# Gated cross-attention with residual, then a multi-layer gated feed-forward network

A Trainium2 kernel in raw Bass, and a series of changes to it. Each change is traced through the code, then its result is given.

The kernel handles eight blocks of 256 tokens, each normalised with `bn_stats` on VectorE and a power on GPSIMD, transposed on TensorE, scored against context features, gated by a gelu and weighed back into the residual. Blocks 0 and 1 form a prologue with its own assignment of banks: block 0 runs in halves through `piece(j)` and `carried(j)`, and block 1's scores go to `P[0]` while its other results use `P[3]`. `layer1` then runs matmul groups through a turn of six PSUM banks, with ScalarE applying silu and VectorE multiplying into `H`. Later layers use operand rings `TH` and `TL` of eight slots and weight buffers `WR` and `WB` of three slots. Each engine has its own queue and only semaphore waits order the engines; a flag in `ft` selects a plain recomputation at the end.

## The inputs

The reference program's inputs, by name, type and shape:

~~~text
x: float32 [8, 256, 256]
ctx_1024: float32 [8, 120, 256]
L0_ffn_w1_w: float32 [1024, 256]
L0_ffn_w1_s: float32 [1024]
L0_ffn_w2_w: float32 [1024, 256]
L0_ffn_w2_s: float32 [1024]
L0_ffn_h1_w: float32 [1024, 1024]
L0_ffn_h1_s: float32 [1024]
L0_ffn_h2_w: float32 [1024, 1024]
L0_ffn_h2_s: float32 [1024]
L0_ffn_w3_w: float32 [256, 1024]
L0_ffn_w3_s: float32 [256]
~~~

## The kernel

This version passes the check below. Parts that the changes do not touch are left out, as marked.

~~~python
import concourse.bass as bass
from concourse import mybir
from contextlib import ExitStack
NB = 8
TB = 256
D = 256
S = 120
F = 1024
NT = 4
TT = 512
NC = 2
EPS = 1e-5
NP = 7
ORDER = {0: (0, 5, 1, 2, 3, 4, 6), 1: (0, 1, 2, 3, 4, 5, 6)}
FRESH = {0: (0, 1), 1: (0, 1, 5)}
BLOCK = {0: 0, 5: 1, 6: 3}
STORED = {2: 0, 3: 1, 4: 2, 1: 3}
FILLED = {(0, 0): 0, (0, 1): 28, (0, 2): 56, (1, 0): 72, (1, 1): 100, (1, 2): 128, (2, 0): 144}
ENTRIES = {(0, 0): 0, (0, 1): 7, (0, 2): 14, (1, 0): 15, (1, 1): 22, (1, 2): 29}
RING = 8
WRING = 3
SMALL = 1.0 / 32
GUARDS = 6
TURN = ((4, 5, 6, 7, 0, 1), (6, 7, 0, 1, 4, 5))
TURN0 = (6, 7, 0, 1, 4, 5)
FIRST = (0, 1, 4, 5)
SETS = ((6, 7, 0, 1), (2, 3, 4, 5))
SPIN = (13, 1)
def xattn_ffn(nc, x, ctx_tok, ctx_feat, w12, h1, h2, w3, cols, s3, out):
    f32, f32r, u16, i32 = mybir.dt.float32, mybir.dt.float32r, mybir.dt.uint16, mybir.dt.int32
    bf16, f16 = mybir.dt.bfloat16, mybir.dt.float16
    ALU, ACT = mybir.AluOpType, mybir.ActivationFunctionType
    AX = mybir.AxisListType
    ctx = ExitStack()
    with ctx:
        def sb(name, shape, dt, where=ctx):
            return where.enter_context(nc.sbuf_tensor(name, shape, dt))
        def sem(name):
            return ctx.enter_context(nc.semaphore(name))
# ... lines 40 to 52 left out
        with early:
# ... lines 54 to 65 left out
            ghh = sb("ghh", [S, TB], f32, early)
            gX = sb("gX", [128, 2, TB], f32, early)
            gSL = sb("gSL", [128, TB], f32, early)
            gA = sb("gA", [128, 8, TB], f32, early)
            gB = sb("gB", [128, 8, TB], f32, early)
            gy = sb("gy", [128, 2, D], f32, early)
            gz = sb("gz", [128, 1], f32, early)
        xs = sb("xs", [128, 16, D], f32)
        H = [sb("H0", [128, 8, 2, TT], f32), sb("H1", [128, 8, 2, TT], f32)]
        TH = sb("TH", [128, RING, TT], f16)
        TL = sb("TL", [128, RING, TT], f32r)
        WR = [sb(f"WR{i}", [128, 4 * 512], f32r) for i in range(WRING)]
        WB = [sb(f"WB{i}", [128, 4 * 512], bf16) for i in range(WRING)]
        W12 = sb("W12", [128, 2, 2, 2, 512], f32r)
        X = sb("X", [128, 2, 2, 2, TT], f32r)
        SLY = sb("SLY", [128, 4, TT], f32)
        SL, Y = SLY[:, 0:2, :], SLY[:, 2:4, :]
# ... lines 83 to 91 left out
        wS = {n: nc.dram_tensor(f"blocks_{n}", [len(STORED), 128, 4, 512], bf16, kind="Internal").ap() for n in ("h1", "h2")}
        P = [ctx.enter_context(nc.psum_tensor(f"P{i}", [128, 512], f32)) for i in range(8)]
# ... lines 94 to 127 left out
        g_xt, g_s, g_gl, g_h, g_o, g_x2 = (sem(f"g_{n}") for n in ("xt", "s", "gl", "h", "o", "x2"))
        g_m, g_sl, g_A, g_B, g_C, g_m3, g_y, g_y2 = (sem(f"g_{n}") for n in ("m", "sl", "A", "B", "C", "m3", "y", "y2"))
        x_v = x.rearrange("(b p j) d -> b p j d", j=2, p=128)
        out_v = out.rearrange("(b p j) d -> b p j d", j=2, p=128)
        def side(b):
            return P[2 + b % 2]
        def scored(b):
            return (P[0] if b == 1 else side(b))[0:S, 0:TB]
        def piece(j):
            return P[(2, 5)[j]]
        def carried(j):
            return P[(1, 4)[j]][:, 0:D]
        def half_done(eng, j, early, n, late):
            if j == 0:
                eng.wait_ge(early, n)
            else:
                eng.wait_ge(late, 1)
        def gate_no(t, m, p=1):
            return 8 * p + m if t == 0 else 8 + 8 * t + m
        def bank1(t, i, p=1):
            return P[(TURN0 if (t, p) == (0, 0) else TURN[t % 2])[i % 6]]
        def tokens1(t, p):
            return slice(p * TB, (p + 1) * TB) if t == 0 else slice(0, TT)
        LOWER_FIRST = {(0, 2), (0, 4)} | {(1, p) for p in (0, 2, 4, 6)}
        def nth(L, s):
            return ORDER[L].index(s)
        def fill(c, L, s, kk):
            return FILLED[c, L] + 4 * nth(L, s) + kk
        def fill4(c, half, k):
            return FILLED[c, 2] + 8 * (1 - half) + k
        def source(c, L):
            return H[(c + L) % 2]
        def target(c, L):
            return H[(c + L + 1) % 2]
        def layer_no(c, L):
            return 2 * c + L
# ... lines 164 to 167 left out
        def entry(c, L, s):
            return ENTRIES[c, L] + nth(L, s)
        def product_done(eng, c, L, s, m):
            if m < 3:
                eng.wait_ge(s_p, 3 * (7 * layer_no(c, L) + nth(L, s)) + m + 1)
            else:
                eng.wait_ge(s_th if (L, s) in LOWER_FIRST else s_tf, fill(c, L, s, 3) + 1)
        def consumed(eng, t, i, p=1):
            eng.wait_ge((s_sl, s_g)[i % 2], gate_no(t, i // 2, p) + 1)
        def consumed_last(eng, t, n):
            consumed(eng, t, max(i for i in range(16) if TURN[t % 2][i % 6] == n))
        KEPT = {0: 0, 1: 4, 2: 8}
        ADDED = {(0, 0): 0, (0, 1): 8, (1, 0): 20, (1, 1): 28}
        TOTAL = {(0, 1): 0, (1, 1): 4, (0, 0): 8}
        def kept(eng, c, L, s, m):
            eng.wait_ge(s_sn, 12 * layer_no(c, L) + KEPT[s] + m + 1)
        def added(eng, c, L, blk, m):
            eng.wait_ge(s_cd, ADDED[c, L] + TOTAL[blk] + m + 1)
        MADE = 1
# ... lines 187 to 191 left out
        def upper_weights_in(eng, r):
            eng.wait_ge(s_wb[r % WRING], 16 * (r // WRING + 1))
        GELU = ({(0, 0): 0, (0, 1): 4, (1, 1): 8, (1, 0): 12}, {(0, 1): 0, (1, 1): 4, (0, 0): 8, (1, 0): 12})
        def gelu_done(eng, c, L, k, half):
            eng.wait_ge(s_ge, 16 * (2 * c + L) + GELU[L][k // 4, half] + k % 4 + 1)
# ... lines 197 to 201 left out
        PLAIN = {0: (0, 0), 3: (1, 1), 5: (1, 0)}
        SUMS = {1: ((0, 1), (0, 0), (0, 0), 0), 2: ((1, 1), (0, 0), (0, 0), 4), 6: ((1, 0), (0, 0), (0, 0), 8),
                4: ((1, 1), (0, 1), (0, 1), 12)}
        def tile(buf, block, kk):
            return buf[:, 4 * block[0] + kk, block[1], :]
        PAIRS = ((0, 0), (0, 1), (1, 1), (1, 0))
        def raw(p):
            L, a = PAIRS[p]
            return H[L][:, 4 * a:4 * a + 4, 1, :].bitcast(bf16)
        def raw_left(eng, p):
            eng.wait_ge(s_S[p], 16)
        def operand(c, L, s, kk):
            return tile(source(c, L), PLAIN[s] if s in PLAIN else SUMS[s][2], kk)
        TESTS = 22
        BESIDE = {(0, 0, 6): (0, 1), (0, 1, 0): (2,), (0, 1, 1): (3,), (0, 1, 2): (4,), (0, 1, 3): (5,),
# ... lines 217 to 220 left out
        def beside(c, L, s):
            return BESIDE.get((c, L, s), ())
# ... lines 223 to 246 left out
        def _(eng):
            def load_x(b):
                eng.dma_start(xs[:, 2 * b:2 * b + 2, :], x_v[b]).then_inc(s_x[b], 16)
            def load_cf(t):
                if t >= 2:
                    eng.wait_ge(s_s, 2 * (t - 1))
                eng.dma_start(cf[:, t % 2, :, :, :], ctx_feat[:, t, :, :, :]).then_inc(s_cf[t], 16)
            def load_ct(t):
                if t >= 2:
                    eng.wait_ge(s_o, 2 * (t - 1))
                eng.dma_start(ct[:, t % 2, :, :], ctx_tok[:, 2 * t:2 * t + 2, :]).then_inc(s_ct[t], 16)
# ... lines 258 to 262 left out
            def load_check(i):
                if i in (0, 1, 13, 14):
                    eng.wait_ge(s_g, gate_no(1 if i < 2 else 3, 7) + 1)
                elif i in (9, 10):
                    eng.wait_ge(s_s, 8)
                elif i < 13:
                    eng.wait_ge(s_fl, i - 1)
# ... lines 270 to 279 left out
            for j in range(2):
                eng.dma_start(xs[:, j, :], x_v[0, :, j, :]).then_inc(s_x0[j], 16)
            eng.dma_start(cf[:, 0, 0, :, :], ctx_feat[:, 0, 0, :, :]).then_inc(e_cf, 16)
            load_x(1)
            eng.dma_start(ct[:, 0, 0, :], ctx_tok[:, 0, :]).then_inc(e_ct, 16)
            eng.dma_start(cf[:, 0, 1, :, :], ctx_feat[:, 0, 1, :, :]).then_inc(s_cf[0], 16)
            eng.dma_start(ct[:, 0, 1, :], ctx_tok[:, 1, :]).then_inc(s_ct[0], 16)
            load_x(2)
            eng.dma_start(sc[:, :], cols).then_inc(s_sc, 16)
            eng.wait_ge(s_w12[0], 16)
            load_x(3)
            eng.wait_ge(s_w12[1], 16)
            load_cf(1)
            load_ct(1)
            for p in range(4):
                sums_out(p)
            load_check(0)
            load_check(1)
# ... lines 298 to 308 left out
            for q in range(4):
                eng.wait_ge(s_y2, q + 1)
                b = (2, 3, 0, 1)[q]
                eng.dma_start(out_v[b], xs[:, 2 * b:2 * b + 2, :]).then_inc(s_out, 16)
            for i in range(9, TESTS):
                load_check(i)
            for q in range(2):
                eng.wait_ge(s_y2, 4 + q + 1)
                eng.dma_start(out_v[6 + q], xs[:, 12 + 2 * q:14 + 2 * q, :]).then_inc(s_out, 16)
            for j in range(4):
                eng.wait_ge(s_y2, 6 + j + 1)
                eng.dma_start(out_v[4 + j // 2, :, j % 2, :], xs[:, 8 + j, :]).then_inc(s_out, 16)
            eng.wait_ge(s_ft, 1)
            v = eng.value_load(ft[0:1, 0:1].bitcast(i32))
            with eng.If(v != 0):
                eng.wait_ge(s_out, 16 * (NB + 2))
                for v_, n in enumerate(("w1", "w2")):
                    for i in range(2):
# ... lines 327 to 329 left out
                for b in range(NB):
# ... lines 331 to 336 left out
                    eng.dma_start(out_v[b], gx[:, :, :]).then_inc(g_out, 16)
                eng.wait_ge(g_out, 16 * NB)
            eng.wait_ge(s_out, 16 * (NB + 2))
        @block.gpsimd
        def _(eng):
# ... lines 342 to 348 left out
            def rstd(norm, b):
                eng.wait_ge(s_mv[norm], b + 1)
                eng.tensor_tensor(rs[:, norm, b % 4, :], mv[:, norm, b % 4, :, 1], mhalf[:, :], ALU.pow).then_inc(s_rs[norm], 1)
            def rstd_half(norm, j):
                half_done(eng, j, e_mv, norm + 1, s_mv[norm])
                eng.tensor_tensor(rs[:, norm, 0, j:j + 1], mv[:, norm, 0, j, 1:2], mhalf[:, 0:1],
                                  ALU.pow).then_inc(e_rs if j == 0 else s_rs[norm], 1)
            def load_w12(i):
                eng.dma_start(W12[:, i, :, :, :], w12[:, i, :, :, :]).then_inc(s_w12[i], 16)
            def place(r):
                return WR[r % WRING][:, :]
            def upper_place(r):
                return WB[r % WRING][:, :]
# ... lines 362 to 365 left out
            def load_upper_block(r, w, blk):
                if r >= WRING:
                    reuse_upper(eng, r - WRING)
                eng.dma_start(upper_place(r).rearrange("p (k o) -> p k o", k=4), w[:, :, blk, :]).then_inc(s_wb[r % WRING], 16)
            def load_w(c, L, s):
                load_upper_block(entry(c, L, s), (h1, h2)[L], BLOCK[s])
                load_block(entry(c, L, s), (h1, h2)[L], BLOCK[s])
# ... lines 373 to 396 left out
            rstd(0, 1)
            eng.wait_ge(s_rs[0], 2)
            eng.wait_ge(s_nm, 1)
            for j in range(2):
                eng.tensor_scalar(xn[0][:, 1, j, :], xs[:, 2 + j, :], nm[:, j:j + 1], rs[:, 0, 1, j:j + 1],
                                  ALU.add, ALU.mult).then_inc(e_xn, 1)
            rstd_half(1, 0)
            rstd_half(1, 1)
            load_w12(1)
            rstd(1, 1)
            load_upper_block(0, h1, BLOCK[0])
            rstd(0, 2)
            load_upper_block(MADE, h1, BLOCK[5])
            load_block(0, h1, BLOCK[0])
            load_raw(0)
# ... lines 412 to 458 left out
        def _(eng):
            def magnitude(i):
                eng.wait_ge(s_chk[i % 4], 16 * (i // 4 + 1))
                eng.activation(tested(i), tested(i), ACT.Abs).then_inc(s_ab, 1)
            def table(func):
                eng.activation(spare[:, :], mhalf[:, :], func)
            def copy_t(b):
                eng.wait_ge(s_tr[0], b + 1)
                if b >= 2:
                    eng.wait_ge(s_s, b - 1)
                eng.activation(xt[:, b % 2, :, :], side(b)[:, :].rearrange("p (c t) -> p c t", c=2),
                               ACT.Copy).then_inc(s_xt, 1)
            def act_s(b):
                eng.wait_ge(s_s, b + 1)
                if b >= 2:
                    eng.wait_ge(s_h, b - 1)
                eng.activation(gl[:, b % 2, :], scored(b), ACT.Gelu_apprx_tanh).then_inc(s_gl, 1)
            def first(b):
                t = b // 2
                eng.wait_ge(s_tr[1], b + 1)
                if t >= 2 and b % 2 == 0:
                    eng.wait_ge(s_mm1, 16 * t)
                eng.activation(X[:, t % 2, 0, :, (b % 2) * TB:(b % 2 + 1) * TB],
                               side(b)[:, :].rearrange("p (c t) -> p c t", c=2), ACT.Copy).then_inc(s_X0, 1)
            def copy_half(j):
                half_done(eng, j, e_tr, 1, s_tr[0])
                eng.activation(xt[:, 0, :, j * 128:(j + 1) * 128], piece(j)[:, 0:TB].rearrange("p (c t) -> p c t", c=2),
                               ACT.Copy).then_inc(e_xt if j == 0 else s_xt, 1)
            def act_half(j):
                half_done(eng, j, e_s, 1, s_s)
                eng.activation(gl[:, 0, j * 128:(j + 1) * 128], piece(j)[0:S, 0:128],
                               ACT.Gelu_apprx_tanh).then_inc(e_gl if j == 0 else s_gl, 1)
            def copy_t_by_chunk():
                eng.wait_ge(s_tr[0], 2)
                for c in range(2):
                    eng.activation(xt[:, 1, c, :], side(1)[:, c * TB:(c + 1) * TB], ACT.Copy).then_inc((e_xt, s_xt)[c], 1)
            def keep_half(j):
                eng.wait_ge(s_xn[1], j + 1)
                eng.activation(xs[:, j, :], carried(j), ACT.Copy).then_inc(s_keep[j], 1)
            def first_half(j):
                half_done(eng, j, e_tr, 2, s_tr[1])
                eng.activation(X[:, 0, 0, :, j * 128:(j + 1) * 128], piece(j)[:, 0:TB].rearrange("p (c t) -> p c t", c=2),
                               ACT.Copy).then_inc(e_X0 if j == 0 else s_X0, 1)
            def silu(t, m, p=1):
                g = gate_no(t, m, p)
                eng.wait_ge(s_mm1, 2 * g + 1)
                if g >= 2:
                    eng.wait_ge(s_g, g - 1)
                if (t, m) == (2, 0):
                    eng.wait_ge(s_fl, 9)
                at = tokens1(t, p)
                eng.activation(SL[:, g % 2, at], bank1(t, 2 * m, p)[:, at], ACT.Silu, scale=sc[:, m:m + 1]).then_inc(s_sl, 1)
            def hi(c, L, s, kk):
                f = fill(c, L, s, kk)
# ... lines 513 to 516 left out
                if f >= RING:
                    eng.wait_ge(s_th, f - RING + 1)
                    eng.wait_ge(s_lo, f - RING + 1)
                eng.activation(TH[:, f % RING, :], operand(c, L, s, kk), ACT.Copy).then_inc(s_hi, 1)
            def hi4(c, half, k):
                f = fill4(c, half, k)
                gelu_done(eng, c, 1, k, half)
                eng.wait_ge(s_th, f - RING + 1)
                eng.wait_ge(s_lo, f - RING + 1)
                eng.activation(TH[:, f % RING, :], target(c, 1)[:, k, half, :], ACT.Copy, scale=SMALL).then_inc(s_hi, 1)
            def make_rounded(half):
                eng.wait_ge(s_wb[MADE], 16)
                at = slice(half * 1024, (half + 1) * 1024)
                eng.activation(WR[MADE][:, at], WB[MADE][:, at], ACT.Copy).then_inc(s_conv, 1)
            def snap(c, L, s, m):
                to = ({0: (1, 0), 1: (1, 1), 2: (0, 1)}, {0: (0, 0), 1: (1, 0), 2: (0, 1)})[L][s]
                product_done(eng, c, L, s, m)
                if (c, L, s) in ((0, 0, 1), (0, 0, 2)):
                    raw_left(eng, s + 1)
                eng.activation(tile(target(c, L), to, m), bank(c, L, s, m)[:, :], ACT.Copy).then_inc(s_sn, 1)
            def put_back(c, m):
                consumed_last(eng, 2 * c + 1, SETS[0][m])
                eng.activation(bank(c, 0, 2, m)[:, :], tile(target(c, 0), (1, 0), m), ACT.Copy).then_inc(s_pre, 1)
            def gelu(c, L, blk, m):
                col = 16 + 8 * L + 4 * blk[0] + m
# ... lines 542 to 617 left out
            def layer1(t):
                for m in range(8 if t == 0 else 0):
                    silu(0, m, 0)
                    if m == 4:
                        first(1)
                    if m == 6:
                        copy_t(2)
                for m in range(8):
                    silu(t, m)
                    if t == 0 and m == 5:
                        copy_t(3)
                    if t == 2 and m in (3, 4):
                        copy_t(3 + m)
                    if t % 2 == 0 and m % 2 == 1:
                        hi(t // 2, 0, 0, m // 2)
                    if t % 2 == 1 and 3 <= m <= 6:
                        hi(t // 2, 0, 1, m - 3)
                    if (t, m) in BESIDE1:
                        magnitude(BESIDE1[t, m])
            table(ACT.Gelu_apprx_tanh)
            copy_half(0)
            copy_half(1)
            act_half(0)
            act_half(1)
            copy_t_by_chunk()
            keep_half(0)
            act_s(1)
            first_half(0)
            first_half(1)
            keep_half(1)
            table(ACT.Silu)
            eng.wait_ge(s_sc, 16)
            layer1(0)
            early_products(0)
            layer1(1)
# ... lines 653 to 675 left out
                    early_products(1)
                    layer1(3)
                    late_products(1)
            eng.wait_ge(s_ft, 1)
            v = eng.value_load(ft[0:1, 0:1].bitcast(i32))
            with eng.If(v != 0):
                with eng.Fori(0, NB) as b:
                    eng.wait_ge(g_tr, 2 * b + 1)
                    eng.activation(gxt[:, :, :], P[0][:, :].rearrange("p (c t) -> p c t", c=2), ACT.Copy).then_inc(g_xt, 1)
                    eng.wait_ge(g_s, b + 1)
                    eng.activation(ggl[:, :], P[1][0:S, 0:TB], ACT.Gelu_apprx_tanh).then_inc(g_gl, 1)
                    eng.wait_ge(g_tr, 2 * b + 2)
                    eng.activation(gX[:, :, :], P[0][:, :].rearrange("p (c t) -> p c t", c=2), ACT.Copy).then_inc(g_xt, 1)
                    for m in range(8):
                        eng.wait_ge(g_m, 24 * b + m + 1)
# ... lines 691 to 697 left out
        def _(eng):
            def stats(norm, b):
                spread(norm, b)
                gather(norm, b)
            def spread(norm, b):
                if norm == 0:
                    eng.wait_ge(s_x[b], 16)
                for j in range(2):
                    eng.bn_stats(st[:, norm, b % 4, j, 0:6], xs[:, 2 * b + j, :]).then_inc(s_st[norm], 1)
            def gather(norm, b):
                eng.wait_ge(s_st[norm], 2 * b + 2)
# ... lines 709 to 711 left out
            def scale(norm, b):
                if b >= 2:
                    eng.wait_ge(s_tr[norm], b - 1)
                eng.wait_ge(s_mv[norm], b + 1)
                eng.wait_ge(s_rs[norm], b + 1)
                for j in range(2):
                    eng.tensor_scalar(xn[norm][:, b % 2, j, :], xs[:, 2 * b + j, :], mv[:, norm, b % 4, j, 0:1],
                                      rs[:, norm, b % 4, j:j + 1], ALU.subtract, ALU.mult).then_inc(s_xn[norm], 1)
            def stats_half(j):
                eng.wait_ge(s_x0[j], 16)
                eng.bn_stats(st[:, 0, 0, j, 0:6], xs[:, j, :]).then_inc(s_st[0], 1)
                eng.wait_ge(s_st[0], j + 1)
                eng.bn_aggr(mv[:, 0, 0, j, :], st[:, 0, 0, j, :]).then_inc(e_mv if j == 0 else s_mv[0], 1)
            def spread_half(j):
                half_done(eng, j, e_o, 1, s_o)
                eng.bn_stats(st[:, 1, 0, j, 0:6], carried(j)).then_inc(s_st[1], 1)
            def gather_half(j):
                eng.wait_ge(s_st[1], j + 1)
                eng.bn_aggr(mv[:, 1, 0, j, :], st[:, 1, 0, j, :]).then_inc(e_mv if j == 0 else s_mv[1], 1)
            def scale_half(norm, j):
                half_done(eng, j, e_mv, norm + 1, s_mv[norm])
                half_done(eng, j, e_rs, norm + 1, s_rs[norm])
                eng.tensor_scalar(xn[norm][:, 0, j, :], carried(j) if norm else xs[:, j, :], mv[:, norm, 0, j, 0:1], rs[:, norm, 0, j:j + 1],
                                  ALU.subtract, ALU.mult).then_inc(s_xn[norm], 1)
            def gate_half(j):
                half_done(eng, j, e_gl, 1, s_gl)
                at = slice(j * 128, (j + 1) * 128)
                eng.tensor_tensor(hh[:, 0, at], piece(j)[0:S, 0:128], gl[:, 0, at],
                                  ALU.mult).then_inc(e_h if j == 0 else s_h, 1)
            def second_half(j):
                half_done(eng, j, e_X0, 1, s_X0)
                at = slice(j * 128, (j + 1) * 128)
                last = eng.tensor_tensor(X[:, 0, 1, :, at], piece(j)[:, 0:TB].rearrange("p (c t) -> p c t", c=2),
                                         X[:, 0, 0, :, at].bitcast(f32), ALU.subtract)
                if j == 1:
                    last.then_inc(s_X1, 1)
            def gate(b):
                eng.wait_ge(s_gl, b + 1)
                if b >= 2:
                    eng.wait_ge(s_o, b - 1)
                eng.tensor_tensor(hh[:, b % 2, :], scored(b), gl[:, b % 2, :], ALU.mult).then_inc(s_h, 1)
            def resid(b):
                add_in(b)
                stats(1, b)
            def add_in(b):
                eng.wait_ge(s_o, b + 1)
                r = xs[:, 2 * b:2 * b + 2, :]
                eng.tensor_tensor(r, side(b)[:, :].rearrange("p (j d) -> p j d", j=2), r, ALU.add).then_inc(s_x2, 1)
                eng.wait_ge(s_x2, b)
            def second(b):
                t = b // 2
                eng.wait_ge(s_X0, b + 1)
                at = slice((b % 2) * TB, (b % 2 + 1) * TB)
                eng.tensor_tensor(X[:, t % 2, 1, :, at], side(b)[:, :].rearrange("p (c t) -> p c t", c=2),
                                  X[:, t % 2, 0, :, at].bitcast(f32), ALU.subtract).then_inc(s_X1, 1)
            def both(t, m, p=1):
                g = gate_no(t, m, p)
                eng.wait_ge(s_mm1, 2 * g + 2)
                eng.wait_ge(s_sl, g + 1)
                if t == 1 and m % 4 == 0:
                    raw_left(eng, m // 4)
                at = tokens1(t, p)
                eng.scalar_tensor_tensor(out=source(t // 2, 0)[:, m, t % 2, at], in0=bank1(t, 2 * m + 1, p)[:, at],
                                         scalar=sc[:, 8 + m:9 + m], in1=SL[:, g % 2, at],
                                         op0=ALU.mult, op1=ALU.mult).then_inc(s_g, 1)
            def add(c, L, s, kk):
                one, two, to, at = SUMS[s]
# ... lines 779 to 800 left out
            def lo4(c, half, k):
# ... lines 802 to 804 left out
                eng.scalar_tensor_tensor(out=TL[:, f % RING, :], in0=target(c, 1)[:, k, half, :], scalar=SMALL,
                                         in1=TH[:, f % RING, :], op0=ALU.mult, op1=ALU.subtract).then_inc(s_lo, 1)
            def guard():
                eng.tensor_tensor(mag[:, 0:8], sc[:, 0:8], sc[:, 8:16], ALU.mult).then_inc(s_q, 1)
                eng.scalar_tensor_tensor(out=mag[:, 8:24], in0=sc[:, 16:32], scalar=-1.0, in1=sc[:, 16:32],
                                         op0=ALU.mult, op1=ALU.max).then_inc(s_qa, 1)
                eng.wait_ge(s_q, 1)
                eng.scalar_tensor_tensor(out=mag[:, 0:8], in0=mag[:, 0:8], scalar=-1.0, in1=mag[:, 0:8],
                                         op0=ALU.mult, op1=ALU.max).then_inc(s_qa, 1)
                eng.wait_ge(s_qa, 2)
                eng.tensor_reduce(most[:, :], mag[:, :].rearrange("p (v m) -> p v m", v=3), AX.X, ALU.max).then_inc(s_most, 1)
# ... lines 816 to 931 left out
            def last(c, half, q):
# ... lines 933 to 944 left out
                eng.scalar_tensor_tensor(out=y, in0=p[:, :].rearrange("p (j d) -> p j d", j=2), scalar=1.0 / SMALL,
                                         in1=s3b[:, :].rearrange("p (j d) -> p j d", j=1).broadcast_to([128, 2, D]),
                                         op0=ALU.mult, op1=ALU.mult).then_inc(s_y, 1)
                eng.wait_ge(s_y, n + 1)
                r = xs[:, 4 * t + 2 * q:4 * t + 2 * q + 2, :]
                eng.tensor_tensor(r, y, r, ALU.add).then_inc(s_y2, 1)
            def final(j):
                eng.wait_ge(s_m4, 3 + j + 1)
                at = slice((j % 2) * D, (j % 2 + 1) * D)
                eng.scalar_tensor_tensor(out=Y[:, j // 2, at], in0=P[(SETS[0] + SETS[1])[2 + j]][:, 0:D], scalar=1.0 / SMALL,
                                         in1=s3b[:, :], op0=ALU.mult, op1=ALU.mult).then_inc(s_y, 1)
                eng.wait_ge(s_y, 6 + j + 1)
                eng.tensor_tensor(xs[:, 8 + j, :], Y[:, j // 2, at], xs[:, 8 + j, :], ALU.add).then_inc(s_y2, 1)
            def layer1(t):
                for m in range(8 if t == 0 else 0):
                    both(0, m, 0)
                    if m == 0:
                        stats(0, 2)
                    if m == 1:
                        scale(1, 1)
                    if m == 2:
                        scale(0, 2)
                    if m == 4:
                        second(1)
                    if m == 7:
                        stats(0, 3)
                for m in range(8):
                    both(t, m)
                    if t == 0 and m == 1:
                        scale(0, 3)
                    if t == 2 and m < 2:
                        scale(0, 6 + m)
                    if t % 2 == 1 and 2 <= m <= 5:
                        add(t // 2, 0, 1, m - 2)
                    if t % 2 == 1 and m >= 4:
                        lo(t // 2, 0, 1, m - 4)
                    if t % 2 == 0 and m in (3, 5, 7):
                        lo(t // 2, 0, 0, m // 2 - 1)
                    if (t, m) in BESIDE1:
                        test(BESIDE1[t, m])
                if t % 2 == 0:
                    lo(t // 2, 0, 0, 3)
# ... lines 987 to 996 left out
            eng.wait_ge(s_mv[0], 2)
            eng.tensor_scalar(nm[:, :], mv[:, 0, 1, :, 0], -1.0, None, ALU.mult).then_inc(s_nm, 1)
            gate_half(0)
            gate_half(1)
            spread_half(0)
            gather_half(0)
            spread_half(1)
            gather_half(1)
            scale_half(1, 0)
            scale_half(1, 1)
            gate(1)
            second_half(0)
            second_half(1)
            add_in(1)
            stats(1, 1)
            eng.wait_ge(s_sc, 16)
            layer1(0)
# ... lines 1014 to 1047 left out
                    eng.tensor_reduce(ft[0:1, 0:1], P[SETS[1][3]][0:1, 0:TESTS + GUARDS], AX.X, ALU.max).then_inc(s_ft, 1)
                    for j in range(4):
                        final(j)
            eng.wait_ge(s_ft, 1)
            v = eng.value_load(ft[0:1, 0:1].bitcast(i32))
            with eng.If(v != 0):
                with eng.Fori(0, NB) as b:
                    eng.wait_ge(g_in, 48 * (b + 1))
                    for norm in range(2):
                        n = 2 * b + norm
                        if norm:
                            eng.wait_ge(g_o, b + 1)
                            eng.tensor_tensor(gx[:, :, :], P[2][:, :].rearrange("p (j d) -> p j d", j=2), gx[:, :, :], ALU.add).then_inc(g_x2, 1)
                            eng.wait_ge(g_x2, b + 1)
                        for j in range(2):
                            eng.bn_stats(gst[:, j, :], gx[:, j, :]).then_inc(g_st, 1)
                        eng.wait_ge(g_st, 2 * n + 2)
                        eng.memset(gz[:, :], 0.0)
                        for j in range(2):
                            agg = eng.bn_aggr(gmv[:, j, :], gst[:, j, :])
                        agg.then_inc(g_mv, 1)
                        eng.wait_ge(g_mv, n + 1)
                        eng.wait_ge(g_rs, n + 1)
                        for j in range(2):
                            eng.tensor_scalar(gxn[:, j, :], gx[:, j, :], gmv[:, j, 0:1], grs[:, j:j + 1],
                                              ALU.subtract, ALU.mult).then_inc(g_xn, 1)
                        if norm == 0:
                            eng.wait_ge(g_gl, b + 1)
                            eng.tensor_tensor(ghh[:, :], P[1][0:S, 0:TB], ggl[:, :], ALU.mult).then_inc(g_h, 1)
                    for m in range(8):
                        eng.wait_ge(g_sl, 8 * b + m + 1)
                        eng.scalar_tensor_tensor(out=gA[:, m, :], in0=P[4][:, 0:TB], scalar=sc[:, 8 + m:9 + m], in1=gSL[:, :],
                                                 op0=ALU.mult, op1=ALU.mult).then_inc(g_A, 1)
                    eng.wait_ge(g_m3, b + 1)
                    for j in range(2):
                        eng.tensor_tensor(gy[:, j, :], P[5][:, j * D:(j + 1) * D], s3b[:, :], ALU.mult).then_inc(g_y, 1)
                    eng.wait_ge(g_y, 2 * b + 2)
                    eng.tensor_tensor(gx[:, :, :], gy[:, :, :], gx[:, :, :], ALU.add).then_inc(g_y2, 1)
        @block.tensor
        def _(eng):
            def turn(norm, b):
                if norm == 0 and b >= 2:
                    eng.wait_ge(s_X1, b - 1)
                if norm == 0 and b in (4, 5):
                    gelu_done(eng, 0, 1, b, 0)
                for j in range(2):
                    if (norm, b) == (0, 1):
                        eng.wait_ge(e_xn, j + 1)
                    else:
                        eng.wait_ge(s_xn[norm], 2 * b + j + (-1 if norm == 0 else 1))
                    for c in range(2):
                        out_ = eng.transpose(side(b)[:, c * TB + j * 128:c * TB + (j + 1) * 128],
                                             xn[norm][:, b % 2, j, c * 128:(c + 1) * 128], ident[:, :])
                out_.then_inc(s_tr[norm], 1)
            def score(b):
                eng.wait_ge(s_cf[b // 2], 16)
                if b != 1:
                    eng.wait_ge(s_xt, b + 1)
                for c in range(2):
                    if b == 1:
                        eng.wait_ge(*((e_xt, 2), (s_xt, 2))[c])
                    out_ = eng.matmul(scored(b), cf[:, (b // 2) % 2, b % 2, c, :], xt[:, b % 2, c, :],
                                      start=(c == 0), stop=(c == 1))
                out_.then_inc(s_s, 1)
            def weigh(b):
                eng.wait_ge(s_ct[b // 2], 16)
                eng.wait_ge(s_h, b + 1)
                for j in range(2):
                    out_ = eng.matmul(side(b)[:, j * D:(j + 1) * D], hh[:, b % 2, j * 128:(j + 1) * 128],
                                      ct[0:S, (b // 2) % 2, b % 2, :], start=True, stop=True)
                out_.then_inc(s_o, 1)
            def first_free(t, i, p=1):
                c = t // 2
                if i >= 6:
                    consumed(eng, t, i - 6, p)
# ... lines 1123 to 1134 left out
            def group(t, i, p=1):
                m, v = divmod(i, 2)
                at = tokens1(t, p)
                for k in range(2):
                    for h in range(2):
                        w = W12[:, m // 4, v, k, (m % 4) * 128:(m % 4 + 1) * 128]
                        out_ = eng.matmul(bank1(t, i, p)[:, at], w, X[:, t % 2, h, k, at],
                                          start=(k == 0 and h == 0), stop=(k == 1 and h == 1))
                return out_
            def bank_free(c, L, s, m):
                if L == 0:
                    if s == 0:
                        consumed_last(eng, 2 * c, FIRST[m])
                    if s == 5:
                        kept(eng, c, 0, 0, m)
                    if s == 1:
                        if m >= 2:
                            consumed_last(eng, 2 * c + 1, SETS[1][m])
                        else:
                            eng.wait_ge(s_X1, 4 * c + 3 + m)
                    if s == 2:
                        eng.wait_ge(s_pre, 4 * c + m + 1)
                    if s == 3:
                        kept(eng, c, 0, 1, m)
                    if s == 4:
                        kept(eng, c, 0, 2, m)
                    if s == 6:
                        added(eng, c, 0, (1, 1), m)
                else:
                    if s == 0:
                        added(eng, c, 0, (0, 1), m)
                    if s == 1:
                        gelu_done(eng, c, 0, 4 + m, 0)
                    if s in (2, 3, 4):
                        kept(eng, c, 1, s - 2, m)
                    if s == 5:
                        added(eng, c, 1, (0, 1), m)
                    if s == 6:
                        added(eng, c, 1, (1, 1), m)
            def product(c, L, s):
                r = entry(c, L, s)
                lower_first = (L, s) in LOWER_FIRST
                def upper(kk, m):
                    at = kk * 512 + m * 128
                    return eng.matmul(bank(c, L, s, m)[:, :], WB[r % WRING][:, at:at + 128], TH[:, fill(c, L, s, kk) % RING, :],
                                      start=(not lower_first and s in FRESH[L] and kk == 0),
                                      stop=(lower_first and kk == 3), skip_group_check=True)
                def lower(kk, m):
                    at = kk * 512 + m * 128
                    return eng.matmul(bank(c, L, s, m)[:, :], WR[r % WRING][:, at:at + 128], TL[:, fill(c, L, s, kk) % RING, :],
                                      start=(lower_first and s in FRESH[L] and kk == 0),
                                      stop=(not lower_first and kk == 3), skip_group_check=True)
                one, two = (lower, upper) if lower_first else (upper, lower)
                ready = (s_lo, s_hi) if lower_first else (s_hi, s_lo)
                used = (s_tf, s_th) if lower_first else (s_th, s_tf)
                if lower_first:
                    weights_in(eng, r)
                else:
                    upper_weights_in(eng, r)
                if (L, s) in ((0, 5), (0, 6)):
                    for m in range(4):
                        for kk in range(4):
                            if m == 0:
                                eng.wait_ge(ready[0], fill(c, L, s, kk) + 1)
                            if kk == 0:
                                bank_free(c, L, s, m)
                            out_ = one(kk, m)
                            if m == 3:
                                out_.then_inc(used[0], 1)
                else:
                    for kk in range(4):
                        eng.wait_ge(ready[0], fill(c, L, s, kk) + 1)
                        for m in (2, 3, 0, 1) if (L, s, kk) == (0, 1, 0) else range(4):
                            if kk == 0:
                                bank_free(c, L, s, m)
                            out_ = one(kk, m)
                        out_.then_inc(used[0], 1)
                if (L, s) == (0, 0):
                    weigh(4 * c + 2)
                    weigh(4 * c + 3)
                if (L, s) == (0, 5):
                    turn(1, 4 * c + 2)
                    turn(1, 4 * c + 3)
                if lower_first:
                    upper_weights_in(eng, r)
                else:
                    weights_in(eng, r)
                for m in range(4):
                    for kk in range(4):
                        if m == 0:
                            eng.wait_ge(ready[1], fill(c, L, s, kk) + 1)
                        out_ = two(kk, m)
                        if m == 3:
                            out_.then_inc(used[1], 1)
                        elif kk == 3:
                            out_.then_inc(s_p, 1)
# ... lines 1231 to 1288 left out
                    weigh(5)
                if (half, k, upper) == (0, 7, True):
                    turn(1, 4)
                    turn(1, 5)
            def layer1(t):
                if t == 0:
                    eng.wait_ge(s_X1, 1)
                    for i in range(16):
                        if i % 8 == 0:
                            eng.wait_ge(s_w12[i // 8], 16)
                        if i in (3, 4):
                            eng.wait_ge(s_keep[i - 3], 1)
                        if i >= 6:
                            consumed(eng, 0, i - 6, 0)
                        group(0, i, 0).then_inc(s_mm1, 1)
                        if i == 9:
                            turn(1, 1)
                        if i == 12:
                            turn(0, 2)
                eng.wait_ge(s_X1, 2 * t + 2)
                for i in range(16):
                    first_free(t, i)
                    group(t, i).then_inc(s_mm1, 1)
                    attend(t, i)
            def carry_half(j):
                eng.wait_ge(s_x0[j], 16)
                eng.matmul(carried(j), ident[:, :], xs[:, j, :], start=True, stop=False)
            def turn_half(norm, j):
                eng.wait_ge(s_xn[norm], j + 1)
                for c in range(2):
                    out_ = eng.transpose(piece(j)[:, c * 128:(c + 1) * 128], xn[norm][:, 0, j, c * 128:(c + 1) * 128], ident[:, :])
                out_.then_inc(e_tr if j == 0 else s_tr[norm], 1)
            def score_half(j):
                eng.wait_ge(e_cf, 16)
                half_done(eng, j, e_xt, 1, s_xt)
                for c in range(2):
                    out_ = eng.matmul(piece(j)[0:S, 0:128], cf[:, 0, 0, c, :], xt[:, 0, c, j * 128:(j + 1) * 128],
                                      start=(c == 0), stop=(c == 1))
                out_.then_inc(e_s if j == 0 else s_s, 1)
            def weigh_half(j):
                eng.wait_ge(e_ct, 16)
# ... lines 1330 to 1342 left out
            weigh_half(0)
            weigh_half(1)
            turn(0, 1)
            score(1)
            turn_half(1, 0)
            turn_half(1, 1)
            weigh(1)
            for c in range(NC):
                layer1(2 * c)
                product(c, 0, 0)
                product(c, 0, 5)
                layer1(2 * c + 1)
                for s in ORDER[0][2:]:
# ... lines 1356 to 1430 left out
_INS = ["x", "ctx_tok", "ctx_feat", "w12", "h1", "h2", "w3", "cols", "s3"]
def kernel(x, ctx_1024, L0_ffn_w1_w, L0_ffn_w1_s, L0_ffn_w2_w, L0_ffn_w2_s, L0_ffn_h1_w, L0_ffn_h1_s,
# ... lines 1433 to 1436 left out
    def by_input(w):
        w = np.asarray(w)
        return w.T.reshape(-1, 128, w.shape[0]).transpose(1, 0, 2)
    def by_block(w):
        w = np.asarray(w).T.reshape(2, 4, 128, 2, 512)
        return w.transpose(2, 1, 3, 0, 4).reshape(128, 4, 4, 512)
# ... lines 1443 to 1456 left out
    for name in _INS:
        a = np.ascontiguousarray(arrays[name])
        given[f"in_{name}"] = a
        args.append(nc.dram_tensor(f"in_{name}", a.shape, mybir.dt.from_np(a.dtype), kind="ExternalInput").ap())
    args.append(nc.dram_tensor("out", (NB * TB, D), mybir.dt.float32, kind="ExternalOutput").ap())
# ... lines 1462 to 1465 left out
~~~

## The check

Each version is built for the chip and then run in the instruction-level simulator with its race detector on. The run must end, and the outputs must be finite and agree with the reference within bounds. A version can fail by a data race (a PSUM bank conflict among them), a semaphore race, a deadlock, NaN or inf, wrong values, a read of memory that it has not written, or a refusal by the build. The simulator fills memory that was never written with NaN and refuses most reads of bytes that still belong to an earlier tile.

## Change 1, to the kernel above

~~~diff
--- before.py
+++ after.py
@@ -284,9 +284,9 @@
             eng.dma_start(ct[:, 0, 0, :], ctx_tok[:, 0, :]).then_inc(e_ct, 16)
             eng.dma_start(cf[:, 0, 1, :, :], ctx_feat[:, 0, 1, :, :]).then_inc(s_cf[0], 16)
             eng.dma_start(ct[:, 0, 1, :], ctx_tok[:, 1, :]).then_inc(s_ct[0], 16)
-            load_x(2)
             eng.dma_start(sc[:, :], cols).then_inc(s_sc, 16)
             eng.wait_ge(s_w12[0], 16)
+            load_x(2)
             load_x(3)
             eng.wait_ge(s_w12[1], 16)
             load_cf(1)
@@ -488,17 +488,17 @@
                 half_done(eng, j, e_s, 1, s_s)
                 eng.activation(gl[:, 0, j * 128:(j + 1) * 128], piece(j)[0:S, 0:128],
                                ACT.Gelu_apprx_tanh).then_inc(e_gl if j == 0 else s_gl, 1)
+            def keep_half(j):
+                eng.wait_ge(s_xn[1], j + 1)
+                eng.activation(xs[:, j, :], carried(j), ACT.Copy).then_inc(s_keep[j], 1)
             def copy_t_by_chunk():
                 eng.wait_ge(s_tr[0], 2)
                 for c in range(2):
                     eng.activation(xt[:, 1, c, :], side(1)[:, c * TB:(c + 1) * TB], ACT.Copy).then_inc((e_xt, s_xt)[c], 1)
-            def keep_half(j):
-                eng.wait_ge(s_xn[1], j + 1)
-                eng.activation(xs[:, j, :], carried(j), ACT.Copy).then_inc(s_keep[j], 1)
-            def first_half(j):
-                half_done(eng, j, e_tr, 2, s_tr[1])
-                eng.activation(X[:, 0, 0, :, j * 128:(j + 1) * 128], piece(j)[:, 0:TB].rearrange("p (c t) -> p c t", c=2),
-                               ACT.Copy).then_inc(e_X0 if j == 0 else s_X0, 1)
+            def first_half_1():
+                eng.wait_ge(s_tr[1], 1)
+                eng.activation(X[:, 0, 0, :, 128:256], piece(1)[:, 0:TB].rearrange("p (c t) -> p c t", c=2),
+                               ACT.Copy).then_inc(s_X0, 1)
             def silu(t, m, p=1):
                 g = gate_no(t, m, p)
                 eng.wait_ge(s_mm1, 2 * g + 1)
@@ -642,8 +642,7 @@
             copy_t_by_chunk()
             keep_half(0)
             act_s(1)
-            first_half(0)
-            first_half(1)
+            first_half_1()
             keep_half(1)
             table(ACT.Silu)
             eng.wait_ge(s_sc, 16)
@@ -738,6 +737,9 @@
                 at = slice(j * 128, (j + 1) * 128)
                 eng.tensor_tensor(hh[:, 0, at], piece(j)[0:S, 0:128], gl[:, 0, at],
                                   ALU.mult).then_inc(e_h if j == 0 else s_h, 1)
+            def first_half_0():
+                eng.wait_ge(e_tr, 2)
+                eng.tensor_copy(X[:, 0, 0, :, 0:128], piece(0)[:, 0:TB].rearrange("p (c t) -> p c t", c=2)).then_inc(e_X0, 1)
             def second_half(j):
                 half_done(eng, j, e_X0, 1, s_X0)
                 at = slice(j * 128, (j + 1) * 128)
@@ -1004,6 +1006,7 @@
             gather_half(1)
             scale_half(1, 0)
             scale_half(1, 1)
+            first_half_0()
             gate(1)
             second_half(0)
             second_half(1)
~~~

The change moves the copy of the first half of block 0 into `X` from ScalarE to VectorE as `first_half_0`, ahead of `gate(1)`, and issues `load_x(2)` after the `s_w12[0]` wait. Two things are to be checked: whether every reader of `X[:, 0, 0, :, 0:128]` is ordered after `first_half_0`, and whether its wait on `e_tr` depends on nothing VectorE issues later.

`first_half_0` writes `X[:, 0, 0, :, 0:128]` and raises `e_X0` to 1. Its readers are `second_half(0)` on VectorE and the `group(0, i, 0)` matmuls on TensorE. `second_half(0)` waits for `e_X0` at 1 through `half_done`. That wait matters on the shared queue, because the Trainium skill's page "VectorE: DVE Perf Modes" says queue order alone does not make a read-after-write safe there. TensorE waits for `s_X1` at 1, raised by `second_half(1)`, which is queued behind that wait. Both readers follow the write.

`e_tr` reaches 2 with `turn_half(1, 0)`, which TensorE issues after `score(1)` and before `weigh(1)`. It waits for `s_xn[1]` at 1, from `scale_half(1, 0)`, ahead of `first_half_0`. `score(1)` needs `copy_t_by_chunk`, which needs `turn(0, 1)`, which needs `e_xn`; GPSIMD raises that after `s_nm`, set before `gate_half(0)`. On TensorE `weigh(1)` is the first to need `gate(1)`, and it stands behind `turn_half(1, 0)`, so no circle forms. `load_x(2)` is first read by `stats(0, 2)`, inside `layer1(0)`.

Verdict: it passes the check.

Result: the version passed the check.

## Change 2, to the kernel above

~~~diff
--- before.py
+++ after.py
@@ -284,11 +284,11 @@
             eng.dma_start(ct[:, 0, 0, :], ctx_tok[:, 0, :]).then_inc(e_ct, 16)
             eng.dma_start(cf[:, 0, 1, :, :], ctx_feat[:, 0, 1, :, :]).then_inc(s_cf[0], 16)
             eng.dma_start(ct[:, 0, 1, :], ctx_tok[:, 1, :]).then_inc(s_ct[0], 16)
-            load_x(2)
             eng.dma_start(sc[:, :], cols).then_inc(s_sc, 16)
             eng.wait_ge(s_w12[0], 16)
+            load_x(2)
+            eng.wait_ge(s_w12[1], 16)
             load_x(3)
-            eng.wait_ge(s_w12[1], 16)
             load_cf(1)
             load_ct(1)
             for p in range(4):
@@ -402,6 +402,7 @@
                                   ALU.add, ALU.mult).then_inc(e_xn, 1)
             rstd_half(1, 0)
             rstd_half(1, 1)
+            eng.wait_ge(s_h, 2)
             load_w12(1)
             rstd(1, 1)
             load_upper_block(0, h1, BLOCK[0])
@@ -488,6 +489,11 @@
                 half_done(eng, j, e_s, 1, s_s)
                 eng.activation(gl[:, 0, j * 128:(j + 1) * 128], piece(j)[0:S, 0:128],
                                ACT.Gelu_apprx_tanh).then_inc(e_gl if j == 0 else s_gl, 1)
+            def act_s_by_half():
+                eng.wait_ge(s_s, 2)
+                for j in range(2):
+                    at = slice(j * 128, (j + 1) * 128)
+                    eng.activation(gl[:, 1, at], scored(1)[:, at], ACT.Gelu_apprx_tanh).then_inc((e_gl, s_gl)[j], 1)
             def copy_t_by_chunk():
                 eng.wait_ge(s_tr[0], 2)
                 for c in range(2):
@@ -641,7 +647,7 @@
             act_half(1)
             copy_t_by_chunk()
             keep_half(0)
-            act_s(1)
+            act_s_by_half()
             first_half(0)
             first_half(1)
             keep_half(1)
@@ -738,6 +744,12 @@
                 at = slice(j * 128, (j + 1) * 128)
                 eng.tensor_tensor(hh[:, 0, at], piece(j)[0:S, 0:128], gl[:, 0, at],
                                   ALU.mult).then_inc(e_h if j == 0 else s_h, 1)
+            def gate_by_half():
+                eng.wait_ge(s_s, 2)
+                for j in range(2):
+                    at = slice(j * 128, (j + 1) * 128)
+                    eng.wait_ge(*((e_gl, 2), (s_gl, 2))[j])
+                    eng.tensor_tensor(hh[:, 1, at], scored(1)[:, at], gl[:, 1, at], ALU.mult).then_inc((e_h, s_h)[j], 1)
             def second_half(j):
                 half_done(eng, j, e_X0, 1, s_X0)
                 at = slice(j * 128, (j + 1) * 128)
@@ -1004,7 +1016,7 @@
             gather_half(1)
             scale_half(1, 0)
             scale_half(1, 1)
-            gate(1)
+            gate_by_half()
             second_half(0)
             second_half(1)
             add_in(1)
@@ -1111,8 +1123,11 @@
                 out_.then_inc(s_s, 1)
             def weigh(b):
                 eng.wait_ge(s_ct[b // 2], 16)
-                eng.wait_ge(s_h, b + 1)
+                if b != 1:
+                    eng.wait_ge(s_h, b + 1)
                 for j in range(2):
+                    if b == 1:
+                        eng.wait_ge(*((e_h, 2), (s_h, 2))[j])
                     out_ = eng.matmul(side(b)[:, j * D:(j + 1) * D], hh[:, b % 2, j * 128:(j + 1) * 128],
                                       ct[0:S, (b // 2) % 2, b % 2, :], start=True, stop=True)
                 out_.then_inc(s_o, 1)
~~~

The change splits block 1's gelu, gating and weighing into halves signalled through `e_gl` and `e_h`, holds `load_w12(1)` until `s_h` reaches 2, and issues `load_x(2)` and `load_x(3)` later. Two things are to be checked: whether the wait on `s_h` depends on nothing GPSIMD issues after it, and whether ScalarE and VectorE never access bank `P[0]` at once in `act_s_by_half` and `gate_by_half`.

`gate_half(1)` raises `s_h` to 1 and the second half of `gate_by_half` raises it to 2. Ahead of it on VectorE, `scale_half(1, 0)` and `scale_half(1, 1)` need `rstd_half(1, 0)` and `rstd_half(1, 1)`, which GPSIMD issues before its new wait. The scores need `e_xn`, also raised before it. The delayed loads of blocks 2 and 3 serve `stats` calls inside `layer1(0)`. The wait depends on nothing behind it.

`scored(1)` is `P[0]`, partitions 0 to 119, for both engines. `act_s_by_half` issues two activations: the first reads columns 0 to 127 and raises `e_gl` from 1 to 2, the second reads columns 128 to 255 and raises `s_gl` to 2. The first multiply of `gate_by_half` waits only for `s_s` at 2 and `e_gl` at 2, then reads `P[0]`. At that moment ScalarE's second activation may be reading the same bank. The Trainium skill's page "PSUM — Partial Sum Buffer" counts a ScalarE read beside a VectorE read in one bank and quadrant as a collision, even at disjoint columns. Nothing orders this pair.

Verdict: it fails with a data race.

Result: the version failed with a data race.

~~~text
PsumBankConflict: PSUM bank conflict (core 0): DVE READ(P0) and the earlier Activation READ(P0) both use PSUM bank 0, partitions 0-31, and nothing orders them: the earlier instruction is Activation instruction #10 and engine DVE is only synchronized with Activation instructions through #9. Two engines may not access one 2048-byte PSUM bank within the same 32-partition quadrant at the same time, reads included and whether or not their bytes overlap (here partitions 0-119 on Activation and 0-119 on DVE): the bank is one single-ported RAM per partition and the hardware does not arbitrate. On trn2 the NEFF runs to completion and NRT reports TRAINIUM_NC_ERROR_TYPE_PSUM_COLLISION (NRT_EXEC_COMPLETED_WITH_ERR, code 1004), a colliding read can return corrupted data and a colliding Activation or DVE write is mostly dropped; measured for every pairing of a PE write, an Activation read or write and a DVE read or write in one block, clean across quadrants and across banks. Order the two with a semaphore wait, or put them on different banks. (neuron-cc's scheduler fences such pairs, in a pass concourse does not run; Tile serializes the accesses to each PSUM bank.)
[cut]
~~~

## Change 3, on top of change 1

~~~diff
--- before.py
+++ after.py
@@ -472,7 +472,7 @@
                 eng.wait_ge(s_s, b + 1)
                 if b >= 2:
                     eng.wait_ge(s_h, b - 1)
-                eng.activation(gl[:, b % 2, :], scored(b), ACT.Gelu_apprx_tanh).then_inc(s_gl, 1)
+                eng.activation(gl[:, b % 2, :], side(b)[0:S, 0:TB], ACT.Gelu_apprx_tanh).then_inc(s_gl, 1)
             def first(b):
                 t = b // 2
                 eng.wait_ge(s_tr[1], b + 1)
~~~

The change makes `act_s(b)` read its scores from `side(b)[0:S, 0:TB]` for every block, where block 1 previously read `scored(b)`. Two things are to be checked: whether `side(1)` holds the result of `score(1)` when `act_s(1)` reads it, and whether `weigh(1)` writes `P[3]` only after that read has finished.

`score(1)` writes `scored(1)`, which is `P[0]`, and raises `s_s` to 2. `act_s(1)` waits for that count and then reads `side(1)[0:S, 0:TB]`, which is `P[3]`. The last writer of `P[3]` before this is `turn(0, 1)`: its transposes fill columns 0 to 255 with the first 128 normalised features of block 1's 256 tokens. `score(1)` leaves that bank alone, and `turn_half` uses `P[2]` and `P[5]`. So `gl[:, 1, :]` receives the gelu of features 0 to 119 in place of the gelu of 120 scores. `gate(1)` then multiplies the real scores in `P[0]` by it.

`weigh(1)` writes `P[3]` after waiting for `s_h` at 2. `gate(1)` raises that count after waiting for `s_gl` at 2, which `act_s(1)` raises on completion. The read therefore ends before the write, and the transposes were already awaited through `s_tr[0]` at 2. Every access is ordered and every value finite, yet `hh[:, 1, :]` holds wrong products. They pass through `weigh(1)` into the residual and the feed-forward layers, so all 256 tokens of block 1 come out wrong.

Verdict: it gives wrong values.

Result: the version gave wrong values.

~~~text
output 0 (8, 256, 256): relative error 9.571e-02 (under 2e-2 is asked for); farthest at (1, 204, 250): -3.0516343116760254 for -5.753224849700928
~~~

## Change 4, on top of change 1

~~~diff
--- before.py
+++ after.py
@@ -1144,6 +1144,14 @@
                         out_ = eng.matmul(bank1(t, i, p)[:, at], w, X[:, t % 2, h, k, at],
                                           start=(k == 0 and h == 0), stop=(k == 1 and h == 1))
                 return out_
+            def half_group(i, h):
+                m, v = divmod(i, 2)
+                at = tokens1(0, 0)
+                for k in range(2):
+                    w = W12[:, m // 4, v, k, (m % 4) * 128:(m % 4 + 1) * 128]
+                    out_ = eng.matmul(bank1(0, i, 0)[:, at], w, X[:, 0, h, k, at],
+                                      start=(h == 0 and k == 0), stop=(h == 1 and k == 1))
+                return out_
             def bank_free(c, L, s, m):
                 if L == 0:
                     if s == 0:
@@ -1295,15 +1303,21 @@
                     turn(1, 5)
             def layer1(t):
                 if t == 0:
+                    eng.wait_ge(s_w12[0], 16)
+                    eng.wait_ge(e_X0, 1)
+                    eng.wait_ge(s_X0, 1)
+                    for i in range(2):
+                        half_group(i, 0)
+                    weigh(1)
                     eng.wait_ge(s_X1, 1)
                     for i in range(16):
-                        if i % 8 == 0:
-                            eng.wait_ge(s_w12[i // 8], 16)
+                        if i == 8:
+                            eng.wait_ge(s_w12[1], 16)
+                        if i >= 6:
+                            consumed(eng, 0, i - 6, 0)
                         if i in (3, 4):
                             eng.wait_ge(s_keep[i - 3], 1)
-                        if i >= 6:
-                            consumed(eng, 0, i - 6, 0)
-                        group(0, i, 0).then_inc(s_mm1, 1)
+                        (half_group(i, 1) if i < 2 else group(0, i, 0)).then_inc(s_mm1, 1)
                         if i == 9:
                             turn(1, 1)
                         if i == 12:
@@ -1349,7 +1363,6 @@
             score(1)
             turn_half(1, 0)
             turn_half(1, 1)
-            weigh(1)
             for c in range(NC):
                 layer1(2 * c)
                 product(c, 0, 0)
~~~

The change splits the first two groups of `layer1(0)` into `half_group` calls over the two parts of `X`, and moves `weigh(1)` between the two passes. Two things are to be checked: whether the partial sums in `P[6]` and `P[7]` survive until the second pass adds to them, and whether the waits now ahead of `weigh(1)` on `e_X0` and `s_X0` can be met without it.

`bank1(0, 0, 0)` is `P[6]` and `bank1(0, 1, 0)` is `P[7]`. In the first pass each bank gets two matmuls, with `start` only at `h` and `k` both 0. The second pass has no `start`, so it adds wherever the written-bits are still set. Between the passes TensorE issues only `weigh(1)`, whose `start=True` matmuls target `P[3]`. By the Trainium skill's page "PSUM — Partial Sum Buffer" such a matmul clears bits in its own bank alone. `silu(0, 0, 0)` waits for `s_mm1` at 1 and `both(0, 0, 0)` for 2, counts raised only by `half_group(i, 1)`. Both sums survive, and no engine reads them unfinished.

`e_X0` comes from `first_half_0`, which needs `turn_half(1, 0)`. `s_X0` comes from `first_half_1`, which needs `turn_half(1, 1)` and stands behind `act_s(1)`, whose wait is on `score(1)`. TensorE issues all three before `layer1(0)`. These two writers cover columns 0 to 127 and 128 to 255 of the `X` part read. The first wait on `weigh(1)`'s result is `add_in(1)`, which VectorE queues behind `second_half(1)`, so `s_X1` also arrives without it.

Verdict: it passes the check.

Result: the version passed the check.

## Change 5, on top of change 4

~~~diff
--- before.py
+++ after.py
@@ -69,7 +69,6 @@
             gA = sb("gA", [128, 8, TB], f32, early)
             gB = sb("gB", [128, 8, TB], f32, early)
             gy = sb("gy", [128, 2, D], f32, early)
-            gz = sb("gz", [128, 1], f32, early)
         xs = sb("xs", [128, 16, D], f32)
         H = [sb("H0", [128, 8, 2, TT], f32), sb("H1", [128, 8, 2, TT], f32)]
         TH = sb("TH", [128, RING, TT], f16)
@@ -131,8 +130,6 @@
         out_v = out.rearrange("(b p j) d -> b p j d", j=2, p=128)
         def side(b):
             return P[2 + b % 2]
-        def scored(b):
-            return (P[0] if b == 1 else side(b))[0:S, 0:TB]
         def piece(j):
             return P[(2, 5)[j]]
         def carried(j):
@@ -400,9 +397,9 @@
             for j in range(2):
                 eng.tensor_scalar(xn[0][:, 1, j, :], xs[:, 2 + j, :], nm[:, j:j + 1], rs[:, 0, 1, j:j + 1],
                                   ALU.add, ALU.mult).then_inc(e_xn, 1)
+            load_w12(1)
             rstd_half(1, 0)
             rstd_half(1, 1)
-            load_w12(1)
             rstd(1, 1)
             load_upper_block(0, h1, BLOCK[0])
             rstd(0, 2)
@@ -472,7 +469,7 @@
                 eng.wait_ge(s_s, b + 1)
                 if b >= 2:
                     eng.wait_ge(s_h, b - 1)
-                eng.activation(gl[:, b % 2, :], scored(b), ACT.Gelu_apprx_tanh).then_inc(s_gl, 1)
+                eng.activation(gl[:, b % 2, :], side(b)[0:S, 0:TB], ACT.Gelu_apprx_tanh).then_inc(s_gl, 1)
             def first(b):
                 t = b // 2
                 eng.wait_ge(s_tr[1], b + 1)
@@ -491,10 +488,6 @@
             def keep_half(j):
                 eng.wait_ge(s_xn[1], j + 1)
                 eng.activation(xs[:, j, :], carried(j), ACT.Copy).then_inc(s_keep[j], 1)
-            def copy_t_by_chunk():
-                eng.wait_ge(s_tr[0], 2)
-                for c in range(2):
-                    eng.activation(xt[:, 1, c, :], side(1)[:, c * TB:(c + 1) * TB], ACT.Copy).then_inc((e_xt, s_xt)[c], 1)
             def first_half_1():
                 eng.wait_ge(s_tr[1], 1)
                 eng.activation(X[:, 0, 0, :, 128:256], piece(1)[:, 0:TB].rearrange("p (c t) -> p c t", c=2),
@@ -639,10 +632,10 @@
             copy_half(1)
             act_half(0)
             act_half(1)
-            copy_t_by_chunk()
-            keep_half(0)
+            copy_t(1)
             act_s(1)
             first_half_1()
+            keep_half(0)
             keep_half(1)
             table(ACT.Silu)
             eng.wait_ge(s_sc, 16)
@@ -678,7 +671,7 @@
             eng.wait_ge(s_ft, 1)
             v = eng.value_load(ft[0:1, 0:1].bitcast(i32))
             with eng.If(v != 0):
-                with eng.Fori(0, NB) as b:
+                for b in range(NB):
                     eng.wait_ge(g_tr, 2 * b + 1)
                     eng.activation(gxt[:, :, :], P[0][:, :].rearrange("p (c t) -> p c t", c=2), ACT.Copy).then_inc(g_xt, 1)
                     eng.wait_ge(g_s, b + 1)
@@ -751,7 +744,7 @@
                 eng.wait_ge(s_gl, b + 1)
                 if b >= 2:
                     eng.wait_ge(s_o, b - 1)
-                eng.tensor_tensor(hh[:, b % 2, :], scored(b), gl[:, b % 2, :], ALU.mult).then_inc(s_h, 1)
+                eng.tensor_tensor(hh[:, b % 2, :], side(b)[0:S, 0:TB], gl[:, b % 2, :], ALU.mult).then_inc(s_h, 1)
             def resid(b):
                 add_in(b)
                 stats(1, b)
@@ -960,11 +953,10 @@
             def layer1(t):
                 for m in range(8 if t == 0 else 0):
                     both(0, m, 0)
-                    if m == 0:
-                        stats(0, 2)
                     if m == 1:
                         scale(1, 1)
-                    if m == 2:
+                        stats(0, 2)
+                    if m == 3:
                         scale(0, 2)
                     if m == 4:
                         second(1)
@@ -1054,7 +1046,7 @@
             eng.wait_ge(s_ft, 1)
             v = eng.value_load(ft[0:1, 0:1].bitcast(i32))
             with eng.If(v != 0):
-                with eng.Fori(0, NB) as b:
+                for b in range(NB):
                     eng.wait_ge(g_in, 48 * (b + 1))
                     for norm in range(2):
                         n = 2 * b + norm
@@ -1065,7 +1057,6 @@
                         for j in range(2):
                             eng.bn_stats(gst[:, j, :], gx[:, j, :]).then_inc(g_st, 1)
                         eng.wait_ge(g_st, 2 * n + 2)
-                        eng.memset(gz[:, :], 0.0)
                         for j in range(2):
                             agg = eng.bn_aggr(gmv[:, j, :], gst[:, j, :])
                         agg.then_inc(g_mv, 1)
@@ -1104,12 +1095,9 @@
                 out_.then_inc(s_tr[norm], 1)
             def score(b):
                 eng.wait_ge(s_cf[b // 2], 16)
-                if b != 1:
-                    eng.wait_ge(s_xt, b + 1)
+                eng.wait_ge(s_xt, b + 1)
                 for c in range(2):
-                    if b == 1:
-                        eng.wait_ge(*((e_xt, 2), (s_xt, 2))[c])
-                    out_ = eng.matmul(scored(b), cf[:, (b // 2) % 2, b % 2, c, :], xt[:, b % 2, c, :],
+                    out_ = eng.matmul(side(b)[0:S, 0:TB], cf[:, (b // 2) % 2, b % 2, c, :], xt[:, b % 2, c, :],
                                       start=(c == 0), stop=(c == 1))
                 out_.then_inc(s_s, 1)
             def weigh(b):
~~~

The change puts block 1's scores in `side(1)`, removes `scored`, `copy_t_by_chunk` and `gz`, unrolls two fallback loops, and moves `load_w12(1)`, `keep_half(0)`, `stats(0, 2)` and `scale(0, 2)`. Two things are to be checked: whether each write of `P[3]` by `score(1)` and `weigh(1)` follows the last read of its earlier contents, and whether `scale(0, 2)` can complete without anything queued behind `turn(0, 2)`.

`turn(0, 1)` fills all 512 columns of `P[3]`, and `copy_t(1)` reads them in one activation that raises `s_xt` from 1 to 2. `score(1)` waits for `s_xt` at 2 before its first matmul, so that read is over. It raises `s_s` to 2; `act_s(1)` waits for that and raises `s_gl` to 2; `gate(1)` waits for that and raises `s_h` to 2; `weigh(1)` waits for that before it writes. `P[3]` has one user at a time.

`turn(0, 2)` follows group 12 and waits for `s_xn[0]` at 3 and 4, from `scale(0, 2)`, now behind `both(0, 3, 0)`. That gate needs `s_mm1` at 2·3+2 = 8 and `s_sl` at 4. Groups 0 to 7 precede the transpose on TensorE, and `silu(0, 3, 0)` precedes `copy_t(2)`. `turn(1, 1)`, after group 9, needs `scale(1, 1)` at `m == 1`. `stats(0, 2)` also stands at `m == 1`, and `rstd(0, 2)` follows a `load_upper_block` whose `r` of 0 skips its wait. `keep_half(0)` waits for `s_xn[1]` at 1 and now stands behind `act_s(1)` and `first_half_1`, which need `score(1)` and `turn_half(1, 1)`; TensorE issues both before group 3 waits for `s_keep[0]`.

Verdict: it passes the check.

Result: the version passed the check.
